# A change to a kernel

A Trainium2 kernel in Tile. Each change is traced through the code before it is run; then its result is given, and at the end why.

## The inputs

The reference program's inputs, by name, type and shape:

~~~text
L0_attn_x: float32 [16, 256, 128]
L0_attn_Wq: float32 [128, 128]
L0_attn_Wk: float32 [128, 128]
L0_attn_Wv: float32 [128, 128]
L0_attn_Wbeta: float32 [64, 128]
L0_attn_bbeta: float32 [64]
L0_attn_Wmix: float32 [64, 128]
L0_attn_bmix: float32 [64]
L0_attn_Wout: float32 [128, 128]
L0_attn_bout: float32 [128]
L0_attn_ln_g: float32 [128]
L0_attn_ln_b: float32 [128]
L0_ffn_Wr: float32 [8, 128]
L0_ffn_W1: float32 [8, 128, 512]
L0_ffn_b1: float32 [8, 512]
L0_ffn_W2: float32 [8, 512, 128]
L0_ffn_b2: float32 [8, 128]
L0_ffn_fw1: float32 [128, 512]
L0_ffn_fb1: float32 [512]
L0_ffn_fw2: float32 [512, 128]
L0_ffn_fb2: float32 [128]
L1_attn_decay: float32 [16]
L1_attn_Wq: float32 [128, 128]
L1_attn_Wv: float32 [128, 128]
L1_attn_Wg: float32 [128, 128]
L1_attn_Wo: float32 [128, 128]
L1_attn_ln_gamma: float32 [128]
L1_attn_ln_beta: float32 [128]
L1_ffn_wqkv: float32 [2, 128, 1536]
L1_ffn_q_scale: float32 [2, 64]
L1_ffn_k_scale: float32 [2, 64]
L1_ffn_wo: float32 [2, 512, 128]
L1_ffn_ln_g: float32 [2, 128]
L1_ffn_ln_b: float32 [2, 128]
L1_ffn_w1: float32 [2, 128, 682]
L1_ffn_b1: float32 [2, 682]
L1_ffn_w2: float32 [2, 341, 128]
L1_ffn_b2: float32 [2, 128]
~~~

## The kernel

This version passes the check below. Parts that the changes do not touch are left out, as marked.

~~~python
from contextlib import ExitStack
import numpy as np
import concourse.bass as bass
import concourse.tile as tile
from concourse import mybir
from concourse._compat import with_exitstack
F32 = mybir.dt.float32
BF16 = mybir.dt.bfloat16
U32 = mybir.dt.uint32
I32 = mybir.dt.int32
AF = mybir.ActivationFunctionType
ALU = mybir.AluOpType
AX = mybir.AxisListType
PSUM = bass.MemoryType.PSUM
P = 128
BATCH = 16
SEQ = 256
D = 128
TOK = BATCH * SEQ
NT = TOK // P
BW = 512
NB = TOK // BW
LN_EPS = 1e-5
NH0, HD0 = 32, 4
BMIN, BMAX = 0.85, 0.9995
DEN_EPS = 1e-6
NE = 8
INTER = 512
NIC = INTER // P
CAP = max(int(1.25 * (TOK * 2 / NE)), 4)
SLOTS = NE * CAP
NOWHERE = 2 * SLOTS
NH1, HD1 = 16, 8
DEPTH = 2
HEADS, DH = 8, 64
WIN = 64
INNER = HEADS * DH
HID = int(D * 4 * 2 / 3)
QK_SCALE = 8.0
NEG = -1e30
FCH = [(0, 128), (128, 128), (256, HID - 256)]
# ... lines 42 to 49 stand in the diff
    return at, n
def _tables():
    f4 = np.float32
    at, n = _layout()
    c = np.zeros((P, n), f4)
    def put(name, a):
        lo, width = at[name]
        c[: a.shape[0], lo : lo + width] = a
    put("ident", np.eye(P, dtype=f4))
    p = np.arange(P)
    same = (p[:, None] // HD0) == (p[None, :] // HD0)
    put("sel", np.concatenate([(same & (p[None, :] % HD0 == cc)) for cc in range(HD0)], 1).astype(f4))
    put("blk", same.astype(f4))
    put("behind", -(p[:, None] > p[None, :]).astype(f4))
    put("rep4", (np.arange(NH0)[:, None] == p[None, :] // HD0).astype(f4))
    put("rep8", (np.arange(NH1)[:, None] == p[None, :] // HD1).astype(f4))
    half = HD0 // 2
    inv = (f4(1.0) / f4(10000.0) ** (np.arange(half, dtype=f4) / f4(half))).astype(f4)
    ang = (np.arange(SEQ, dtype=f4)[:, None] * inv[None, :]).astype(f4)
    cos, sin = np.cos(ang).astype(f4), np.sin(ang).astype(f4)
# ... lines 70 to 72 left out
    hi = np.arange(0, DH, 2, dtype=f4)
# ... lines 74 to 79 left out
    scale = (base[None, :] ** power[:, None]).astype(f4)
    scale = np.concatenate([scale, scale], 1)
    cos, sin = np.cos(fr).astype(f4), np.sin(fr).astype(f4)
    sin = np.concatenate([-sin[:, : DH // 2], sin[:, DH // 2 :]], 1)
    tab = np.stack([cos * scale * f4(QK_SCALE), sin * scale * f4(QK_SCALE), cos / scale, sin / scale])
    put("xpos", tab.reshape(4, 2, P, DH).transpose(2, 0, 1, 3).reshape(P, -1).astype(f4))
    put("desc", np.tile(np.arange(NE, 0, -1, dtype=f4), (P, 1)))
# ... lines 87 to 94 left out
    a = np.concatenate([np.eye(P)] + 4 * [m0] + 4 * [m1], 1)
    return a.astype(ml_dtypes.bfloat16)
@with_exitstack
def tile_kernel(ctx: ExitStack, tc: tile.TileContext, i: dict, out: bass.AP, last: int = 4):
    nc = tc.nc
    pe, dve, act, pool = nc.tensor, nc.vector, nc.scalar, nc.gpsimd
    def mm(o, lhsT, rhs, start=True, stop=True):
        pe.matmul(o, lhsT, rhs, start=start, stop=stop)
    const = ctx.enter_context(tc.tile_pool(name="const", bufs=1))
# ... lines 104 to 122 stand in the diff
    nat["L0_attn_Wbeta"] = load_square("L0_attn_Wbeta", 2 * NH0)
    nat["L0_attn_Wmix"] = load_square("L0_attn_Wmix", 2 * NH0)
# ... lines 125 to 138 stand in the diff
    nc.sync.dma_start(out=fw1, in_=i["L0_ffn_fw1"])
    fw2 = mw.tile([P, NIC, D], F32, name="fw2")
    nc.sync.dma_start(out=fw2, in_=i["L0_ffn_fw2"].rearrange("(c p) d -> p c d", p=P))
    w1 = mw.tile([P, NE, INTER], F32, name="w1")
    w2 = mw.tile([P, NE, NIC, D], F32, name="w2")
    for e in range(NE):
        nc.sync.dma_start(out=w1[:, e, :], in_=i["L0_ffn_W1"][e])
        nc.sync.dma_start(out=w2[:, e, :, :], in_=i["L0_ffn_W2"][e].rearrange("(c p) d -> p c d", p=P))
    brow = mw.tile([(NE + 1) * NIC, P], F32, name="brow")
    act.dma_start(out=brow[0 : NE * NIC, :], in_=i["L0_ffn_b1"].rearrange("e (c p) -> (e c) p", p=P))
    act.dma_start(out=brow[NE * NIC :, :], in_=i["L0_ffn_fb1"].rearrange("(c p) -> c p", p=P))
    b2row = mw.tile([NE + 1, D], F32, name="b2row")
    act.dma_start(out=b2row[0:NE, :], in_=i["L0_ffn_b2"])
# ... lines 152 to 161 stand in the diff
    for l in range(DEPTH):
        r = 2 + 8 * l
        act.dma_start(out=vrow[r : r + 1, :], in_=i["L1_ffn_ln_g"][l : l + 1, :])
        act.dma_start(out=vrow[r + 1 : r + 2, :], in_=i["L1_ffn_ln_b"][l : l + 1, :])
        for part in range(2):
            for ci, (lo, w) in enumerate(FCH):
                q = r + 2 + 3 * part + ci
                act.dma_start(
                    out=vrow[q : q + 1, 0:w],
                    in_=i["L1_ffn_b1"][l : l + 1, part * HID + lo : part * HID + lo + w],
                )
    eps = const.tile([P, 1], F32, name="eps")
    pool.memset(eps, LN_EPS)
    deneps = const.tile([P, 1], F32, name="deneps")
    pool.memset(deneps, DEN_EPS)
    halfc = const.tile([P, 1], F32, name="halfc")
    pool.memset(halfc, 0.5)
    ones = const.tile([P, P], F32, name="ones")
    pool.memset(ones, 1.0)
    xs = tc.dram_tile([SLOTS, D], F32, name="xs")
    ys = tc.dram_tile([SLOTS, D], F32, name="ys")
    zeros = mw.tile([P, 8 * D], F32, name="zeros")
    pool.memset(zeros, 0.0)
    for lo in range(0, SLOTS, 8 * P):
# ... lines 186 to 188 left out
    def stats(mv, n, *parts):
        st = small.tile([P, len(parts), 6], F32, tag="bnst", name="bnst", bufs=4)
        for q, a in enumerate(parts):
            dve.bn_stats(st[:, q, :], a)
        dve.bn_aggr(mv[:, n, :], st.rearrange("p a b -> p (a b)"))
    def rstd(mv, n=NT):
        r = small.tile([P, n], F32, tag="rstd", name="rstd")
        act.activation(r, mv[:, :, 1], AF.Sqrt, bias=eps)
        dve.reciprocal(r, r)
        return r
    def normalize(eng, o, a, mv, r, n):
        eng.tensor_scalar(o, a, mv[:, n, 0:1], r[:, n : n + 1], ALU.subtract, ALU.mult)
    def transposed(ps, name, n=P):
        t = ps.tile([P, BW], F32, tag="tr", name="wtr")
        pe.transpose(t[:, :n], nat[name], ident[:n, :n])
        return t[:, :n]
    with ExitStack() as c:
        ap = c.enter_context(tc.tile_pool(name="a_big", bufs=1))
        wk = c.enter_context(tc.tile_pool(name="a_wk", bufs=2))
        pp = c.enter_context(tc.tile_pool(name="a_pp", bufs=3, space=PSUM))
        nd = c.enter_context(tc.tile_pool(name="a_nd", bufs=3, space=PSUM))
        tr = c.enter_context(tc.tile_pool(name="a_tr", bufs=2, space=PSUM))
        wt = {}
        def new_w(name):
            wt[name] = ap.tile([P, P], F32, name="w_" + name)
            return wt[name]
        for name, key in (("L0_attn_Wq", "q"), ("L0_attn_Wk", "k")):
# ... lines 216 to 245 left out
        t = tr.tile([P, BW], F32, tag="tr", name="btr")
# ... lines 247 to 249 left out
        mv = ap.tile([P, NT, 2], F32, name="mv")
# ... lines 251 to 257 left out
        sel = con("sel").rearrange("p (c q) -> p c q", c=HD0)
        def wtile(tag, bufs=2):
            return wk.tile([P, BW], F32, tag=tag, name=tag, bufs=bufs)
        mv2 = ap.tile([P, NT, 2], F32, name="mv2")
        def front(b):
            pt = tr.tile([P, BW], F32, tag="tr", name="ht")
# ... lines 264 to 267 left out
            hT = wtile("hT")
            act.copy(hT, pt)
            def proj(w):
                o = pp.tile([P, BW], F32, tag="pp", name="pp")
                mm(o, wt[w], hT)
                return o
            def feature(key):
                ps, pr = proj(key), proj(key + "r")
# ... lines 276 to 302 left out
        def back(b, beta, pk, pq, kv, th):
            ys = []
            for m in range(2):
# ... lines 306 to 322 left out
                ys.append(rd)
            pool.tensor_tensor(ys[0], ys[0], ys[1], ALU.add)
            po = tr.tile([P, BW], F32, tag="tr", name="po")
            for j in range(4):
                n = 4 * b + j
                js = slice(j * P, (j + 1) * P)
                mm(po[:, js], ys[0][:, js], wt["o"], stop=False)
                mm(po[:, js], ones[0:1, :], bout, start=False)
                dve.tensor_tensor(h[:, n, :], h[:, n, :], po[:, js], ALU.add)
                stats(mv2, n, h[:, n, :])
        made = front(0)
        for b in range(NB):
            ahead = front(b + 1) if b + 1 < NB else None
            back(b, *made)
            made = ahead
        r = rstd(mv2)
        for n in range(NT):
            normalize(dve, h[:, n, :], h[:, n, :], mv2, r, n)
# ... lines 341 to 353 stand in the diff
    wo = dw.tile([P, DEPTH, INNER // P, D], F32, name="wo")
    fa = dw.tile([P, DEPTH, 2 * HID], F32, name="fa")
    nc.sync.dma_start(out=fa, in_=i["L1_ffn_w1"].rearrange("l p o -> p l o"))
    fb = dw.tile([P, DEPTH, 3, D], F32, name="fb")
    for l in range(DEPTH):
        nc.sync.dma_start(out=wo[:, l], in_=i["L1_ffn_wo"][l].rearrange("(c p) d -> p c d", p=P))
        for ci, (lo, w) in enumerate(FCH):
            nc.sync.dma_start(out=fb[:w, l, ci, :], in_=i["L1_ffn_w2"][l, lo : lo + w, :])
    fb2 = dw.tile([P, DEPTH, D], F32, name="fb2")
    for l in range(DEPTH):
        act.dma_start(out=fb2[:, l, :], in_=i["L1_ffn_b2"][l].partition_broadcast(P))
    qks = dw.tile([P, DEPTH, 2, DH], F32, name="qks")
    for l in range(DEPTH):
        act.dma_start(out=qks[:, l, 0, :], in_=i["L1_ffn_q_scale"][l].partition_broadcast(P))
        act.dma_start(out=qks[:, l, 1, :], in_=i["L1_ffn_k_scale"][l].partition_broadcast(P))
    maskb = dw.tile([P, P + 8 * P], BF16, name="maskb")
    act.dma_start(out=maskb, in_=i["masks"])
    with ExitStack() as c:
        ap = c.enter_context(tc.tile_pool(name="b_big", bufs=1))
        wk = c.enter_context(tc.tile_pool(name="b_wk", bufs=2))
        tr = c.enter_context(tc.tile_pool(name="b_tr", bufs=2, space=PSUM))
        ph = c.enter_context(tc.tile_pool(name="b_ph", bufs=4, space=PSUM))
        py = c.enter_context(tc.tile_pool(name="b_py", bufs=2, space=PSUM))
        wr = ap.tile([P, NE], F32, name="wr")
        act.copy(wr, transposed(tr, "L0_ffn_Wr", NE))
        nb1 = (NE + 1) * NIC
        t = tr.tile([P, BW], F32, tag="tr", name="b1t")
# ... lines 381 to 386 stand in the diff
        r = rstd(mv)
        hT = ap.tile([P, NT, P], F32, name="hT")
        hn = ap.tile([P, NT, D], F32, name="hn")
        lg = ap.tile([P, NT, NE], F32, name="lg")
        for b in range(NB):
            pt = tr.tile([P, BW], F32, tag="tr", name="ht")
            for j in range(4):
                n = 4 * b + j
                normalize(dve, hn[:, n, :], x[:, n, :], mv, r, n)
                pe.transpose(pt[:, j * P : (j + 1) * P], hn[:, n, :], ident)
            act.copy(hT[:, 4 * b : 4 * b + 4, :].rearrange("p n t -> p (n t)"), pt)
            pl = tr.tile([P, BW], F32, tag="tr", name="pl")
            for j in range(4):
                mm(pl[:, j * NE : (j + 1) * NE], hT[:, 4 * b + j, :], wr)
            dve.tensor_copy(lg[:, 4 * b : 4 * b + 4, :].rearrange("p n e -> p (n e)"), pl[:, : 4 * NE])
        def ffn(src, width, wa, bias0, wb, use):
            hid = wk.tile([P, NIC, BW], F32, tag="hid", name="hid")
# ... lines 404 to 409 left out
            t = py.tile([P, BW], F32, tag="py", name="py")
# ... lines 411 to 415 left out
        def rt(tag, shape=S3, dtype=F32):
            return ap.tile(shape, dtype, name="r_" + tag)
        def bc(a):
            return a.unsqueeze(2).to_broadcast(S3)
        desc = con("desc").unsqueeze(1).to_broadcast(S3)
# ... lines 421 to 447 left out
        for e in range(NE):
            el = wk.tile([P, NT], F32, tag="el", name="el")
            dve.tensor_tensor(el, match[:, :, e], ok, ALU.mult)
            pos = tr.tile([P, BW], F32, tag="tr", name="pos")
            mm(pos[:, 0:NT], con("behind"), el)
            mm(pos[:, NT : 2 * NT], ones, el)
            run = wk.tile([P, NT], F32, tag="run", name="run")
            dve.tensor_tensor_scan(run, ones[:, 0:NT], pos[:, NT : 2 * NT], 0.0, ALU.mult, ALU.add)
            dve.tensor_tensor(run, run, pos[:, 0:NT], ALU.add)
            over = wk.tile([P, NT], F32, tag="over", name="over")
# ... lines 458 to 460 left out
            dve.scalar_tensor_tensor(
                place[:, :, e], run, float(e * CAP - 1 - NOWHERE), el, ALU.add, ALU.mult
            )
        into, outof = [], []
        for k in range(2):
            dve.tensor_tensor(t8, oh[k], place, ALU.mult)
            mi = rt(f"sl{k}", [P, NT])
            dve.tensor_reduce(mi, t8, AX.X, ALU.add)
# ... lines 469 to 475 stand in the diff
        for n in range(NT):
            for k in range(2):
                sent.append(pool.indirect_dma_start(
                    out=xs, out_offset=bass.IndirectOffsetOnAxis(ap=into[k][:, n : n + 1], axis=0),
                    in_=hn[:, n, :], in_offset=None, bounds_check=SLOTS - 1, oob_is_err=False,
                ))
        for k, s in enumerate(sent):
            tc.declare_no_dep(s.ins, group="sent", reason="rows of slots that differ")
# ... lines 484 to 490 stand in the diff
        dve.tensor_tensor(sh[1], e2, sh[0], ALU.mult)
        w9 = rt("w9", [P, NT, NE + 1])
        dve.tensor_tensor(oh[0], oh[0], bc(sh[0]), ALU.mult)
        dve.tensor_tensor(oh[1], oh[1], bc(sh[1]), ALU.mult)
        dve.tensor_tensor(w9[:, :, 0:NE], oh[0], oh[1], ALU.add)
        dve.tensor_scalar(w9[:, :, NE], ok, -1.0, 1.0, ALU.mult, ALU.add)
        for b in range(NB):
            tw = tr.tile([P, BW], F32, tag="tr", name="wT")
            for j in range(4):
                pe.transpose(tw[: NE + 1, j * P : (j + 1) * P], w9[:, 4 * b + j, :], ident)
            wT = wk.tile([NE + 1, BW], F32, tag="wT", name="wT")
            act.copy(wT, tw[: NE + 1, :])
            t2 = tr.tile([P, BW], F32, tag="tr", name="bw")
            for j in range(4):
                mm(t2[:, j * P : (j + 1) * P], wT[:, j * P : (j + 1) * P], b2row)
            xb = x[:, 4 * b : 4 * b + 4, :].rearrange("p n d -> p (n d)")
            dve.tensor_tensor(xb, xb, t2, ALU.add)
# ... lines 508 to 513 left out
            ffn(hT[:, 4 * b : 4 * b + 4, :].rearrange("p n t -> p (n t)"), BW, fw1, NE * NIC, fw2, add_fallback)
        for e in range(NE):
            for lo in range(0, CAP, BW):
                width = min(BW, CAP - lo)
                rows = slice(e * CAP + lo, e * CAP + lo + width)
                xe = wk.tile([P, 4, D], F32, tag="xe", name="xe", bufs=4)
                ld = nc.sync.dma_start(
                    out=xe[:, 0 : width // P, :], in_=xs[rows, :].rearrange("(j p) d -> p j d", p=P)
                )
                pt = tr.tile([P, BW], F32, tag="tr", name="et")
                for j in range(width // P):
                    pe.transpose(pt[:, j * P : (j + 1) * P], xe[:, j, :], ident)
                xT = wk.tile([P, BW], F32, tag="xT", name="xT", bufs=3)
                dve.tensor_copy(xT[:, :width], pt[:, :width])
                def keep(t, rows=rows, width=width):
                    ye = wk.tile([P, BW], F32, tag="ye", name="ye", bufs=3)
                    dve.tensor_copy(ye[:, :width], t)
                    nc.sync.dma_start(
                        out=ys[rows, :].rearrange("(j p) d -> p j d", p=P),
# ... lines 533 to 623 stand in the diff
        pm = c.enter_context(tc.tile_pool(name="d_pm", bufs=4, space=PSUM))
        pq = c.enter_context(tc.tile_pool(name="d_pq", bufs=2, space=PSUM))
        pS = c.enter_context(tc.tile_pool(name="d_ps", bufs=2, space=PSUM))
        def bank():
            return pm.tile([P, BW], F32, tag="pm", name="pm")
        def bank2():
            return pq.tile([P, BW], F32, tag="pq", name="pq")
        def powered(o, a, lo, first):
            dve.tensor_scalar(o, a, lo, None, first)
            pool.tensor_tensor(o, o, mhalf.to_broadcast(list(o.shape)), ALU.pow)
        mhalf = ap.tile([P, 1], F32, name="mhalf")
        pool.memset(mhalf, -0.5)
# ... lines 636 to 681 stand in the diff
            def __init__(self, l, n):
                self.l, self.n, self.a = l, n, n % 2
            def project(self):
# ... lines 685 to 691 stand in the diff
                for k in (1, 0):
                    ps = bank2()
                    mm(ps, hTs[l, b][:, j * P : (j + 1) * P], wqkv[:, l, k * INNER : (k + 1) * INNER])
                    sq = wk.tile([P, INNER], F32, tag="sq", name="sq")
                    act.activation(sq, ps, AF.Square)
                    t2 = wk.tile([P, INNER], F32, tag="t2", name="t2", bufs=3)
                    act.copy(t2, ps)
                    wide = lambda a: a.unsqueeze(1).to_broadcast([P, HEADS, DH])
                    dve.tensor_tensor(heads(rot[:, k, :]), heads(ps), wide(tabs[l][:, 2 * k, a, :]), ALU.mult)
                    dve.tensor_reduce(ss[:, j, k, :], heads(sq), AX.X, ALU.add)
                    pool.tensor_tensor(heads(t2), heads(t2), wide(tabs[l][:, 2 * k + 1, a, :]), ALU.mult)
                    halves = lambda a: a.rearrange("p (h z d) -> p h z d", z=2, d=H2)
                    pool.tensor_tensor(halves(rot[:, k, :]), halves(rot[:, k, :]), halves(t2)[:, :, ::-1, :], ALU.add)
            def root(self):
# ... lines 706 to 709 left out
                y = wk.tile([P, n], F32, tag="rn", name="rn")
                t = wk.tile([P, n], F32, tag="nt", name="nt", bufs=1)
# ... lines 712 to 720 left out
            def values(self):
                l, n, a = self.l, self.n, self.a
                ps = bank()
# ... lines 724 to 737 left out
            def turn(self):
# ... lines 739 to 743 left out
                for k in (1, 0):
                    ps = bank()
# ... lines 746 to 749 left out
            def scores(self):
# ... lines 751 to 753 left out
                for q in range(2):
                    S.append(pS.tile([P, 4, P], F32, tag="S", name="S"))
                    mm(S[q].rearrange("p h t -> p (h t)"), identb, mk, stop=False)
                for hp in range(HEADS // 2):
                    for w in range(2):
                        for q in range(2):
                            rows = slice(q * DH, (q + 1) * DH)
                            lo = a * P + w * DH - DH
# ... lines 762 to 777 left out
            def flip(self):
                self.pT = []
                for q in range(2):
                    ps = bank()
# ... lines 782 to 786 left out
            def finish(self):
# ... lines 788 to 790 left out
                for q in range(2):
                    for hp in range(4):
                        for w in range(2):
                            ws = slice(w * DH, (w + 1) * DH)
                            mm(av[q][ws, hp, :], self.pT[q][:, hp, ws], vs_[l, n][w][:, 2 * hp + q, :])
                rc = wk.tile([P, 2, 4, 1], F32, tag="rc", name="rc", bufs=3)
                for q in range(2):
                    dve.reciprocal(rc[:, q], av[q][:, :, DH : DH + 1])
                    dve.tensor_tensor(o[:, :, q, :], av[q][:, :, 0:DH], rc[:, q].to_broadcast([P, 4, DH]), ALU.mult)
            def back(self):
                ps = bank()
                for ci in range(INNER // P):
                    pe.transpose(ps[:, ci * P : (ci + 1) * P], self.o[:, ci].rearrange("p q d -> p (q d)"), ident)
                self.oT = wk.tile([P, INNER], F32, tag="oT", name="oT")
                act.copy(self.oT, ps)
            def outward(self):
                l, n = self.l, self.n
                ps = bank()
                for ci in range(INNER // P):
                    mm(ps[:, :D], self.oT[:, ci * P : (ci + 1) * P], wo[:, l, ci, :], start=ci == 0, stop=ci == INNER // P - 1)
                dve.tensor_tensor(u[:, n, :], u[:, n, :], ps[:, :D], ALU.add)
                if n % 2:
                    q = n // 2
# ... lines 814 to 819 stand in the diff
                self.ns = range(4 * b, 4 * b + 4)
            def measure(self, part):
                for n in self.ns[2 * part : 2 * part + 2]:
                    stats(mv, n, u[:, n, 0:DH], up[:, n, :])
                if part:
                    powered(rs[:, 4 * self.b : 4 * self.b + 4], mv[:, 4 * self.b : 4 * self.b + 4, 1], LN_EPS, ALU.add)
            def rows(self):
                bs = slice(self.ns[0], self.ns[0] + 4)
                dve.scalar_tensor_tensor(nm[:, bs], mv[:, bs, 0], -1.0, rs[:, bs], ALU.mult, ALU.mult)
                self.hn = []
                for n in self.ns:
                    hn = wk.tile([P, D], F32, tag="hn", name="hn", bufs=4)
                    for o, a in ((hn[:, 0:DH], u[:, n, 0:DH]), (hn[:, DH:D], up[:, n, :])):
                        act.activation(o, a, AF.Identity, bias=nm[:, n : n + 1], scale=rs[:, n : n + 1])
                    self.hn.append(hn)
            def columns(self):
                vc = self.vc
                pt = bank()
                for j in range(4):
                    pe.transpose(pt[:, j * P : (j + 1) * P], self.hn[j], ident)
                self.hT = wk.tile([P, BW], F32, tag="hT2", name="hT2", bufs=1)
                act.activation(self.hT, pt, AF.Identity, bias=cols[:, vc + 1 : vc + 2], scale=cols[:, vc : vc + 1])
                ub = u[:, self.ns[0] : self.ns[0] + 4, :]
                pool.tensor_tensor(ub, ub, fb2[:, self.l, :].unsqueeze(1).to_broadcast([P, 4, D]), ALU.add)
# ... lines 844 to 851 left out
            def hidden(self):
                self.hid = wk.tile([P, 3, BW], F32, tag="hid", name="hid", bufs=1)
                for ci, (lo, w) in enumerate(FCH):
                    pa = bank2() if ci < 2 else bank()
                    mm(pa[:w], fa[:, self.l, lo : lo + w], self.hT)
                    dve.scalar_tensor_tensor(
                        self.hid[:w, ci, :], pa[:w], cols[:w, self.vc + 2 + ci : self.vc + 3 + ci], self.ge[ci][:w],
                        ALU.add, ALU.mult,
                    )
            def close(self):
                l, b = self.l, self.b
                po = bank()
                for j in range(4):
                    js = slice(j * P, (j + 1) * P)
                    for ci, (lo, w) in enumerate(FCH):
                        mm(po[:, js], self.hid[:w, ci, js], fb[:w, l, ci, :], start=ci == 0, stop=ci == 2)
                ub = u[:, 4 * b : 4 * b + 4, :].rearrange("p n d -> p (n d)")
                dve.tensor_tensor(ub, ub, po, ALU.add)
                if l == DEPTH - 1:
                    xb = x[:, 4 * b : 4 * b + 4, :].rearrange("p n d -> p (n d)")
                    pool.tensor_tensor(xb, xb, ub, ALU.add)
                    nc.sync.dma_start(
                        out=out.rearrange("b (a p) d -> p (b a) d", p=P)[:, 4 * b : 4 * b + 4, :],
                        in_=x[:, 4 * b : 4 * b + 4, :],
                    )
# ... lines 877 to 895 stand in the diff
                do("raised", 0)
# ... lines 897 to 902 stand in the diff
                feed("gates", 9)
                feed("hidden", 10)
# ... lines 905 to 910 stand in the diff
    "L0_attn_bmix", "L0_attn_Wout", "L0_attn_bout", "L0_attn_ln_g", "L0_attn_ln_b", "L0_ffn_Wr", "L0_ffn_W1",
    "L0_ffn_b1", "L0_ffn_W2", "L0_ffn_b2", "L0_ffn_fw1", "L0_ffn_fb1", "L0_ffn_fw2", "L0_ffn_fb2",
    "L1_attn_decay", "L1_attn_Wq", "L1_attn_Wv", "L1_attn_Wg", "L1_attn_Wo", "L1_attn_ln_gamma",
    "L1_attn_ln_beta", "L1_ffn_wqkv", "L1_ffn_q_scale", "L1_ffn_k_scale", "L1_ffn_wo", "L1_ffn_ln_g",
    "L1_ffn_ln_b", "L1_ffn_w1", "L1_ffn_b1", "L1_ffn_w2", "L1_ffn_b2",
]
def _build(inputs, last=4):
    import concourse.bacc as bacc
    nc = bacc.Bacc("TRN2", target_bir_lowering=False, num_devices=1)
    arrays, args = {}, {}
    given = {n: np.ascontiguousarray(inputs[n]) for n in _INS} | {"consts": _tables(), "masks": _masks()}
    for name, a in given.items():
        arrays[f"in_{name}_dram"] = a
        args[name] = nc.dram_tensor(f"in_{name}_dram", a.shape, mybir.dt.from_np(a.dtype), kind="ExternalInput").ap()
    out = nc.dram_tensor("out_0_dram", (BATCH, SEQ, D), F32, kind="ExternalOutput").ap()
    with tile.TileContext(nc) as tc:
        tile_kernel(tc, args, out, last)
# ... lines 928 to 933 left out
~~~

## The check

Each version is built for the chip and then run in the instruction-level simulator with its race detector on. The run must end, and the outputs must be finite and agree with the reference within bounds. A version can fail by a data race, a semaphore race, a deadlock, NaN or inf, wrong values, a read of memory that it has not written, or a refusal by the build. The simulator fills memory that was never written with NaN and refuses most reads of bytes that still belong to an earlier tile. Tile gives a tile its slot at its first write; tiles of one tag take their slots in the order in which the code first writes them, while other ready work may be reordered; a deadlock over slots is found when the kernel is built.

## Change 1, to the kernel above

~~~diff
--- before.py
+++ after.py
@@ -42,8 +42,8 @@
 def _layout():
     at, n = {}, 0
     for name, width in (
-        ("ident", P), ("sel", 4 * P), ("blk", P), ("behind", P), ("rep4", P), ("rep8", P),
-        ("cos", SEQ), ("sin", SEQ), ("xpos", 4 * 2 * DH), ("desc", NE),
+        ("ident", P), ("sel", 4 * P), ("blk", P), ("rep4", P), ("cos", SEQ), ("sin", SEQ),
+        ("behind", P), ("rep8", P), ("xpos", 4 * 2 * DH), ("desc", NE),
     ):
         at[name] = (n, width)
         n += width
@@ -104,19 +104,27 @@
     small = ctx.enter_context(tc.tile_pool(name="small", bufs=2))
     moe = ExitStack()
     mw = moe.enter_context(tc.tile_pool(name="b_w", bufs=1, side="right"))
+    first = ExitStack()
+    aw = first.enter_context(tc.tile_pool(name="a_w", bufs=1))
     at, ncf = _layout()
-    cf = const.tile([P, ncf], F32, name="cf")
+    na, nb = at["sel"][0], at["behind"][0]
+    cf = [
+        (0, const.tile([P, na], F32, name="cf")),
+        (na, aw.tile([P, nb - na], F32, name="cfa")),
+        (nb, mw.tile([P, ncf - nb], F32, name="cfb")),
+    ]
     x = const.tile([P, NT, D], F32, name="x")
     xin = i["L0_attn_x"].rearrange("b (a p) d -> p (b a) d", p=P)
     nc.sync.dma_start(out=x[:, 0:4, :], in_=xin[:, 0:4, :])
-    act.dma_start(out=cf[:, 0 : at["cos"][0]], in_=i["consts"][:, 0 : at["cos"][0]])
-    act.dma_start(out=cf[:, at["cos"][0] :], in_=i["consts"][:, at["cos"][0] :])
+    for lo, t in cf:
+        act.dma_start(out=t, in_=i["consts"][:, lo : lo + t.shape[1]])
     def con(name, rows=P):
         lo, width = at[name]
-        return cf[:rows, lo : lo + width]
+        at0, t = [g for g in cf if g[0] <= lo][-1]
+        return t[:rows, lo - at0 : lo - at0 + width]
     ident = con("ident")
     def load_square(name, rows=P):
-        t = const.tile([rows, D], F32, name="n_" + name)
+        t = (aw if name.startswith("L0_attn") else mw).tile([rows, D], F32, name="n_" + name)
         nc.sync.dma_start(out=t, in_=i[name])
         return t
     nat = {n: load_square(n) for n in ("L0_attn_Wq", "L0_attn_Wk", "L0_attn_Wv")}
@@ -125,14 +133,14 @@
     nat["L0_attn_Wout"] = load_square("L0_attn_Wout")
     for g in range(1, NB):
         nc.sync.dma_start(out=x[:, 4 * g : 4 * g + 4, :], in_=xin[:, 4 * g : 4 * g + 4, :])
-    bm = const.tile([NH0, 2, 2], F32, name="bm")
+    bm = aw.tile([NH0, 2, 2], F32, name="bm")
     act.dma_start(out=bm[:, 0, :], in_=i["L0_attn_bbeta"].rearrange("(h m) -> h m", m=2))
     act.dma_start(out=bm[:, 1, :], in_=i["L0_attn_bmix"].rearrange("(h m) -> h m", m=2))
-    bout = const.tile([1, D], F32, name="bout")
+    bout = aw.tile([1, D], F32, name="bout")
     act.dma_start(out=bout, in_=i["L0_attn_bout"].unsqueeze(0))
-    g0 = const.tile([P, D], F32, name="g0")
+    g0 = aw.tile([P, D], F32, name="g0")
     act.dma_start(out=g0, in_=i["L0_attn_ln_g"].partition_broadcast(P))
-    b0 = const.tile([P, D], F32, name="b0")
+    b0 = aw.tile([P, D], F32, name="b0")
     act.dma_start(out=b0, in_=i["L0_attn_ln_b"].partition_broadcast(P))
     nat["L0_ffn_Wr"] = load_square("L0_ffn_Wr", NE)
     fw1 = mw.tile([P, INTER], F32, name="fw1")
@@ -152,10 +160,10 @@
     act.dma_start(out=b2row[NE : NE + 1, :], in_=i["L0_ffn_fb2"].unsqueeze(0))
     for n in ("L1_attn_Wq", "L1_attn_Wv", "L1_attn_Wg", "L1_attn_Wo"):
         nat[n] = load_square(n)
-    dec = const.tile([NH1, 1], F32, name="dec")
+    dec = mw.tile([NH1, 1], F32, name="dec")
     act.dma_start(out=dec, in_=i["L1_attn_decay"].unsqueeze(1))
     NV = 2 + 8 * DEPTH
-    vrow = const.tile([NV, P], F32, name="vrow")
+    vrow = mw.tile([NV, P], F32, name="vrow")
     pool.memset(vrow, 0.0)
     act.dma_start(out=vrow[0:1, :], in_=i["L1_attn_ln_gamma"].unsqueeze(0))
     act.dma_start(out=vrow[1:2, :], in_=i["L1_attn_ln_beta"].unsqueeze(0))
@@ -341,13 +349,7 @@
             pool.tensor_tensor(h[:, n, :], h[:, n, :], g0, ALU.mult)
             pool.tensor_tensor(x[:, n, :], x[:, n, :], b0, ALU.add)
             dve.tensor_tensor(x[:, n, :], x[:, n, :], h[:, n, :], ALU.add)
-    def store():
-        o = out.rearrange("b (a p) d -> p (b a) d", p=P)
-        for g in range(NB):
-            nc.sync.dma_start(out=o[:, 4 * g : 4 * g + 4, :], in_=x[:, 4 * g : 4 * g + 4, :])
-    if last == 1:
-        moe.close()
-        return store()
+    first.close()
     dw = ctx.enter_context(tc.tile_pool(name="d_w", bufs=1))
     wqkv = dw.tile([P, DEPTH, 3 * INNER], F32, name="wqkv")
     nc.sync.dma_start(out=wqkv, in_=i["L1_ffn_wqkv"].rearrange("l p o -> p l o"))
@@ -381,6 +383,41 @@
         pe.transpose(t[:, :nb1], brow, ident[:nb1, :nb1])
         b1c = ap.tile([P, nb1], F32, name="b1c")
         act.copy(b1c, t[:, :nb1])
+        cols = dw.tile([P, NV], F32, name="cols")
+        t = tr.tile([P, BW], F32, tag="tr", name="vt")
+        pe.transpose(t[:, :NV], vrow, ident[:NV, :NV])
+        act.copy(cols, t[:, :NV])
+        cw = {}
+        for key in ("q", "v", "g", "o"):
+            cw[key] = dw.tile([P, P], F32, name="c_" + key)
+            act.activation(
+                cw[key], transposed(tr, "L1_attn_W" + key), AF.Identity, scale=0.5 if key == "o" else 1.0
+            )
+        t = tr.tile([P, BW], F32, tag="tr", name="dt")
+        mm(t[:, 0:1], con("rep8", NH1), dec)
+        lamc = dw.tile([P, 1], F32, name="lamc")
+        dve.tensor_copy(lamc, t[:, 0:1])
+        lam = dw.tile([P, 2, SEQ], F32, name="lam")
+        for q in range(2):
+            for z in range(2):
+                dve.tensor_scalar(lam[:, q, z * P : (z + 1) * P], ones, lamc, None, ALU.mult)
+        pool.memset(lam[:, :, 0:1], 0.0)
+        lamf = lam.rearrange("p s t -> p (s t)")
+        H2 = DH // 2
+        xpos = con("xpos").rearrange("p (k a d) -> p k a d", k=4, a=2)
+        tabs = []
+        for l in range(DEPTH):
+            tb = dw.tile([P, 4, 2, DH], F32, name=f"tabs{l}")
+            tabs.append(tb)
+            for k in range(2):
+                sc = qks[:, l, k, :]
+                dve.tensor_tensor(tb[:, 2 * k], xpos[:, 2 * k], sc.unsqueeze(1).to_broadcast([P, 2, DH]), ALU.mult)
+                for z in range(2):
+                    lo, hi = z * H2, (1 - z) * H2
+                    dve.tensor_tensor(
+                        tb[:, 2 * k + 1, :, hi : hi + H2], xpos[:, 2 * k + 1, :, lo : lo + H2],
+                        sc[:, hi : hi + H2].unsqueeze(1).to_broadcast([P, 2, H2]), ALU.mult,
+                    )
         mv = ap.tile([P, NT, 2], F32, name="mv")
         for n in range(NT):
             stats(mv, n, x[:, n, :])
@@ -469,7 +506,7 @@
             idx = rt(f"into{k}", [P, NT], U32)
             dve.tensor_scalar(idx, mi, float(NOWHERE), None, ALU.add)
             into.append(idx)
-            idx = rt(f"outof{k}", [P, NT], U32)
+            idx = dw.tile([P, NT], U32, name=f"outof{k}")
             dve.tensor_scalar(idx, mi, float(NOWHERE), float(SLOTS - 1), ALU.add, ALU.min)
             outof.append(idx)
         sent = []
@@ -484,7 +521,7 @@
             tc.add_to_no_dep_group("sent", s.ins)
         e2 = rt("e2", [P, NT])
         act.activation(e2, m1, AF.Exp)
-        sh = [rt("s1", [P, NT]), rt("s2", [P, NT])]
+        sh = [dw.tile([P, NT], F32, name=f"share{k}") for k in range(2)]
         dve.tensor_scalar(sh[0], e2, 1.0, None, ALU.add)
         dve.reciprocal(sh[0], sh[0])
         dve.tensor_tensor(sh[0], sh[0], ok, ALU.mult)
@@ -533,91 +570,7 @@
                         in_=ye[:, :width].rearrange("p (j d) -> p j d", d=D),
                     )
                 ffn(xT[:, :width], width, w1[:, e, :], e * NIC, w2[:, e, :, :], keep)
-        for n in range(NT):
-            for k in range(2):
-                g = wk.tile([P, D], F32, tag="g", name="g", bufs=8)
-                pool.indirect_dma_start(
-                    out=g, out_offset=None,
-                    in_=ys, in_offset=bass.IndirectOffsetOnAxis(ap=outof[k][:, n : n + 1], axis=0),
-                    bounds_check=SLOTS - 1, oob_is_err=False,
-                )
-                dve.scalar_tensor_tensor(
-                    x[:, n, :], g, sh[k][:, n : n + 1], x[:, n, :], ALU.mult, ALU.add
-                )
     moe.close()
-    if last == 2:
-        return store()
-    cols = dw.tile([P, NV], F32, name="cols")
-    with ExitStack() as c:
-        ap = c.enter_context(tc.tile_pool(name="c_big", bufs=1))
-        wk = c.enter_context(tc.tile_pool(name="c_wk", bufs=2))
-        tr = c.enter_context(tc.tile_pool(name="c_tr", bufs=4, space=PSUM))
-        pp = c.enter_context(tc.tile_pool(name="c_pp", bufs=4, space=PSUM))
-        t = tr.tile([P, BW], F32, tag="tr", name="vt")
-        pe.transpose(t[:, :NV], vrow, ident[:NV, :NV])
-        act.copy(cols, t[:, :NV])
-        wt = {}
-        for key in ("q", "v", "g", "o"):
-            wt[key] = ap.tile([P, P], F32, name="w_" + key)
-            act.copy(wt[key], transposed(tr, "L1_attn_W" + key))
-        t = tr.tile([P, BW], F32, tag="tr", name="dt")
-        mm(t[:, 0:1], con("rep8", NH1), dec)
-        lamc = ap.tile([P, 1], F32, name="lamc")
-        dve.tensor_copy(lamc, t[:, 0:1])
-        lam = ap.tile([P, 2, SEQ], F32, name="lam")
-        for s in range(2):
-            dve.tensor_scalar(lam[:, s, 0:P], ones, lamc, None, ALU.mult)
-            dve.tensor_scalar(lam[:, s, P:SEQ], ones, lamc, None, ALU.mult)
-        pool.memset(lam[:, :, 0:1], 0.0)
-        lamf = lam.rearrange("p s t -> p (s t)")
-        mv = ap.tile([P, NT, 2], F32, name="mv")
-        for n in range(NT):
-            stats(mv, n, x[:, n, :])
-        r = rstd(mv)
-        y = ap.tile([P, NT, D], F32, name="y")
-        gT = ap.tile([P, NB, BW], F32, name="gT")
-        mv2 = ap.tile([P, NT, 2], F32, name="mv2")
-        for b in range(NB):
-            pt = tr.tile([P, BW], F32, tag="tr", name="ht")
-            for j in range(4):
-                n = 4 * b + j
-                hn = wk.tile([P, D], F32, tag="hn", name="hn", bufs=4)
-                normalize(dve, hn, x[:, n, :], mv, r, n)
-                pe.transpose(pt[:, j * P : (j + 1) * P], hn, ident)
-            hT = wk.tile([P, BW], F32, tag="hT", name="hT")
-            act.copy(hT, pt)
-            ps = {}
-            for key in ("v", "q", "g"):
-                ps[key] = pp.tile([P, BW], F32, tag="pp", name="pp")
-                mm(ps[key], wt[key], hT)
-            act.activation(gT[:, b, :], ps["g"], AF.Silu)
-            st = wk.tile([P, BW], F32, tag="st", name="st")
-            dve.tensor_tensor_scan(st, lamf, ps["v"], 0.0, ALU.mult, ALU.add)
-            dve.tensor_tensor(st, st, ps["q"], ALU.mult)
-            pt = tr.tile([P, BW], F32, tag="tr", name="yt")
-            for j in range(4):
-                pe.transpose(pt[:, j * P : (j + 1) * P], st[:, j * P : (j + 1) * P], ident)
-            act.copy(y[:, 4 * b : 4 * b + 4, :].rearrange("p n d -> p (n d)"), pt)
-            for j in range(4):
-                stats(mv2, 4 * b + j, y[:, 4 * b + j, :])
-        r = rstd(mv2)
-        for b in range(NB):
-            pt = tr.tile([P, BW], F32, tag="tr", name="nt")
-            for j in range(4):
-                n = 4 * b + j
-                normalize(pool, y[:, n, :], y[:, n, :], mv2, r, n)
-                pe.transpose(pt[:, j * P : (j + 1) * P], y[:, n, :], ident)
-            yT = wk.tile([P, BW], F32, tag="yT", name="yT")
-            act.activation(yT, pt, AF.Identity, bias=cols[:, 1:2], scale=cols[:, 0:1])
-            pool.tensor_tensor(yT, yT, gT[:, b, :], ALU.mult)
-            po = pp.tile([P, BW], F32, tag="pp", name="po")
-            for j in range(4):
-                js = slice(j * P, (j + 1) * P)
-                mm(po[:, js], yT[:, js], wt["o"])
-            xb = x[:, 4 * b : 4 * b + 4, :].rearrange("p n d -> p (n d)")
-            dve.tensor_tensor(xb, xb, po, ALU.add)
-    if last == 3:
-        return store()
     with ExitStack() as c:
         ap = c.enter_context(tc.tile_pool(name="d_big", bufs=1))
         wk = c.enter_context(tc.tile_pool(name="d_wk", bufs=2))
@@ -636,46 +589,13 @@
         u = ap.tile([P, NT, D], F32, name="u")
         mv = ap.tile([P, NT, 2], F32, name="mv")
         rs = ap.tile([P, NT], F32, name="rs")
-        for b in range(NB):
-            ts = range(4 * b, 4 * b + 4)
-            for n in ts:
-                stats(mv, n, x[:, n, :])
-            powered(rs[:, 4 * b : 4 * b + 4], mv[:, 4 * b : 4 * b + 4, 1], LN_EPS, ALU.add)
-            for n in ts:
-                normalize(dve if n % 2 else pool, u[:, n, :], x[:, n, :], mv, rs, n)
         up = ap.tile([P, NT, DH], F32, name="up")
         upv = up.rearrange("p (b a) d -> p b a d", a=2)
         uv = u.rearrange("p (b a) d -> p b a d", a=2)
         pool.memset(upv[0:1, :, 0, :], 0.0)
         identb = maskb[:, 0:P]
-        xpos = con("xpos").rearrange("p (k a d) -> p k a d", k=4, a=2)
-        H2 = DH // 2
         heads = lambda a: a.rearrange("p (h d) -> p h d", d=DH)
-        tabs = []
-        for l in range(DEPTH):
-            tb = ap.tile([P, 4, 2, DH], F32, name=f"tabs{l}")
-            tabs.append(tb)
-            for k in range(2):
-                sc = qks[:, l, k, :]
-                dve.tensor_tensor(tb[:, 2 * k], xpos[:, 2 * k], sc.unsqueeze(1).to_broadcast([P, 2, DH]), ALU.mult)
-                for z in range(2):
-                    lo, hi = z * H2, (1 - z) * H2
-                    dve.tensor_tensor(
-                        tb[:, 2 * k + 1, :, hi : hi + H2], xpos[:, 2 * k + 1, :, lo : lo + H2],
-                        sc[:, hi : hi + H2].unsqueeze(1).to_broadcast([P, 2, H2]), ALU.mult,
-                    )
         hTs, kTs, vs_, sums, norms = {}, {}, {}, {}, {}
-        def columns(b):
-            pt = bank()
-            for j in range(4):
-                pe.transpose(pt[:, j * P : (j + 1) * P], u[:, 4 * b + j, :], ident)
-            hT = wk.tile([P, BW], F32, tag="hT", name="hT")
-            act.copy(hT[0:DH, :], pt[0:DH, :])
-            hs = hT[DH:P, :].rearrange("p (s t) -> p s t", t=SEQ)
-            ps = pt[DH:P, :].rearrange("p (s t) -> p s t", t=SEQ)
-            pool.memset(hs[:, :, 0:1], 0.0)
-            act.copy(hs[:, :, 1:SEQ], ps[:, :, 0 : SEQ - 1])
-            return hT
         magic = ap.tile([P, 1], F32, name="magic")
         pool.memset(magic, float(0x5F3759DF))
         class Tile:
@@ -685,7 +605,6 @@
                 l, n, a = self.l, self.n, self.a
                 b, j = n // 4, n % 4
                 if j == 0:
-                    hTs[l, b] = columns(b)
                     sums[l, b] = wk.tile([P, 4 * 2 * HEADS], F32, tag="ss", name="ss")
                 self.rot = rot = wk.tile([P, 2, INNER], F32, tag="rot", name="rot", bufs=6)
                 ss = sums[l, b].rearrange("p (j k h) -> p j k h", j=4, k=2)
@@ -814,6 +733,103 @@
                     nc.sync.dma_start(out=upv[1:113, q], in_=uv[0:112, q, :, DH:D])
                     nc.sync.dma_start(out=upv[113:128, q], in_=uv[112:127, q, :, DH:D])
                     nc.sync.dma_start(out=upv[0:1, q, 1, :], in_=uv[127:128, q, 0, DH:D])
+        def columns(l, b):
+            pt = bank()
+            for j in range(4):
+                pe.transpose(pt[:, j * P : (j + 1) * P], u[:, 4 * b + j, :], ident)
+            hTs[l, b] = hT = wk.tile([P, BW], F32, tag="hT", name="hT")
+            act.copy(hT[0:DH, :], pt[0:DH, :])
+            hs = hT[DH:P, :].rearrange("p (s t) -> p s t", t=SEQ)
+            ps = pt[DH:P, :].rearrange("p (s t) -> p s t", t=SEQ)
+            pool.memset(hs[:, :, 0:1], 0.0)
+            act.copy(hs[:, :, 1:SEQ], ps[:, :, 0 : SEQ - 1])
+        class Row:
+            def __init__(self, n):
+                self.n = n
+            def fetch(self):
+                self.g = []
+                for k in range(2):
+                    g = wk.tile([P, D], F32, tag="g", name="g", bufs=4)
+                    pool.indirect_dma_start(
+                        out=g, out_offset=None,
+                        in_=ys, in_offset=bass.IndirectOffsetOnAxis(ap=outof[k][:, self.n : self.n + 1], axis=0),
+                        bounds_check=SLOTS - 1, oob_is_err=False,
+                    )
+                    self.g.append(g)
+            def add(self):
+                for k in range(2):
+                    dve.scalar_tensor_tensor(
+                        x[:, self.n, :], self.g[k], sh[k][:, self.n : self.n + 1], x[:, self.n, :], ALU.mult, ALU.add
+                    )
+        class Decay:
+            def __init__(self, b):
+                self.b, self.ns = b, range(4 * b, 4 * b + 4)
+                self.bs = slice(4 * b, 4 * b + 4)
+            def spread(self, src):
+                self.mv = wk.tile([P, 4, 2], F32, tag="cmv", name="cmv")
+                self.rs = wk.tile([P, 4], F32, tag="crs", name="crs")
+                for j in range(4):
+                    stats(self.mv, j, src(j))
+                powered(self.rs, self.mv[:, :, 1], LN_EPS, ALU.add)
+            def rows(self, src, dst):
+                nm = wk.tile([P, 4], F32, tag="cnm", name="cnm")
+                dve.scalar_tensor_tensor(nm, self.mv[:, :, 0], -1.0, self.rs, ALU.mult, ALU.mult)
+                for j in range(4):
+                    act.activation(dst(j), src(j), AF.Identity, bias=nm[:, j : j + 1], scale=self.rs[:, j : j + 1])
+            def x_row(self, j):
+                return x[:, self.ns[j], :]
+            def y_row(self, j):
+                return self.y[:, j * P : (j + 1) * P]
+            def u_row(self, j):
+                return u[:, self.ns[j], :]
+            def measure_x(self):
+                self.spread(self.x_row)
+            def rows_x(self):
+                self.y = wk.tile([P, BW], F32, tag="cy", name="cy")
+                self.rows(self.x_row, self.y_row)
+            def turn_x(self):
+                pt = bank()
+                for j in range(4):
+                    pe.transpose(pt[:, j * P : (j + 1) * P], self.y_row(j), ident)
+                self.cT = wk.tile([P, BW], F32, tag="cT", name="cT", bufs=1)
+                act.copy(self.cT, pt)
+            def decay(self):
+                ps = {}
+                for key in ("v", "g", "q"):
+                    ps[key] = bank()
+                    mm(ps[key], cw[key], self.cT)
+                st = self.st = wk.tile([P, BW], F32, tag="st", name="st", bufs=1)
+                dve.tensor_tensor_scan(st, lamf, ps["v"], 0.0, ALU.mult, ALU.add)
+                self.gate = wk.tile([P, BW], F32, tag="gate", name="gate", bufs=1)
+                act.activation(self.gate, ps["g"], AF.Tanh, scale=0.5)
+                dve.scalar_tensor_tensor(self.gate, self.gate, 1.0, ps["g"], ALU.add, ALU.mult)
+                dve.tensor_tensor(st, st, ps["q"], ALU.mult)
+            def turn_y(self):
+                pt = bank()
+                for j in range(4):
+                    pe.transpose(pt[:, j * P : (j + 1) * P], self.st[:, j * P : (j + 1) * P], ident)
+                self.y = wk.tile([P, BW], F32, tag="cy", name="cy")
+                act.copy(self.y, pt)
+            def measure_y(self):
+                self.spread(self.y_row)
+            def rows_y(self):
+                self.rows(self.y_row, self.y_row)
+            def gated(self):
+                pt = bank()
+                for j in range(4):
+                    pe.transpose(pt[:, j * P : (j + 1) * P], self.y_row(j), ident)
+                self.st = wk.tile([P, BW], F32, tag="st", name="st", bufs=1)
+                act.activation(self.st, pt, AF.Identity, bias=cols[:, 1:2], scale=cols[:, 0:1])
+                pool.tensor_tensor(self.st, self.st, self.gate, ALU.mult)
+            def project(self):
+                po = bank()
+                for j in range(4):
+                    js = slice(j * P, (j + 1) * P)
+                    mm(po[:, js], self.st[:, js], cw["o"])
+                xb = x[:, self.bs, :].rearrange("p n d -> p (n d)")
+                dve.tensor_tensor(xb, xb, po, ALU.add)
+            def rows_u(self):
+                self.rows(self.x_row, self.u_row)
         class Feed:
             def __init__(self, l, b):
                 self.l, self.b, self.vc = l, b, 2 + 8 * l
@@ -877,19 +893,31 @@
         nm = ap.tile([P, NT], F32, name="nm")
         tiles = [Tile(l, n) for l in range(DEPTH) for n in range(NT)]
         feeds = [Feed(l, b) for l in range(DEPTH) for b in range(NB)]
+        decays = [Decay(b) for b in range(NB)]
+        fetched = [Row(n) for n in range(NT)]
         N = len(tiles)
         with tc.manual_schedule():
-            for t in range(-6, N + 9):
-                def do(step, lag):
-                    if 0 <= t + lag < N:
-                        getattr(tiles[t + lag], step)()
-                def feed(step, lag, *part):
+            for t in range(-22, N + 9):
+                def do(step, lag, of=tiles):
+                    if 0 <= t + lag < len(of):
+                        getattr(of[t + lag], step)()
+                def by_block(of, step, lag, *part):
                     q, r = divmod(t - lag, 4)
-                    if r == 0 and 0 <= q < len(feeds):
-                        getattr(feeds[q], step)(*part)
+                    if r == 0 and 0 <= q < len(of):
+                        getattr(of[q], step)(*part)
+                def feed(*a):
+                    by_block(feeds, *a)
+                def dec(*a):
+                    by_block(decays, *a)
                 do("scores", 0)
                 do("back", -2)
                 feed("columns", 9)
+                dec("turn_x", -14)
+                dec("turn_y", -13)
+                dec("gated", -11)
+                q, r = divmod(t + 7, 4)
+                if r == 0 and 0 <= q < DEPTH * NB:
+                    columns(q // NB, q % NB)
                 do("lower", 0)
                 do("project", 6)
                 do("flip", -1)
@@ -897,6 +925,15 @@
                 do("outward", -2)
                 do("turn", 2)
                 do("values", 3)
+                do("add", 20, fetched)
+                dec("measure_x", -16)
+                dec("rows_x", -15)
+                dec("decay", -14)
+                dec("measure_y", -13)
+                dec("rows_y", -12)
+                dec("project", -10)
+                dec("measure_x", -9)
+                dec("rows_u", -8)
                 feed("measure", 4, 0)
                 feed("measure", 7, 1)
                 feed("rows", 8)
@@ -905,6 +942,7 @@
                 feed("close", 11)
                 do("root", 6)
                 do("unit", 3)
+                do("fetch", 22, fetched)
                 do("finish", -1)
 _INS = [
     "L0_attn_x", "L0_attn_Wq", "L0_attn_Wk", "L0_attn_Wv", "L0_attn_Wbeta", "L0_attn_bbeta", "L0_attn_Wmix",
~~~

### Trace

1. The diff, hunk by hunk.
 - `_layout`: reorders the constants; new order ident, sel, blk, rep4, cos, sin, behind, rep8, xpos, desc.
 - Head: new pool `a_w` (`first`); `cf` becomes three tiles in `const`, `aw` and `mw`; `con` picks one; `load_square` picks `aw` or `mw`.
 - `bm`, `bout`, `g0`, `b0` go to `aw`; `dec`, `vrow` to `mw`.
 - `store` and the `last` exits go; `first.close()` appears.
 - Phase b gains `cols`, `cw`, `lamc`, `lam`, `tabs` in `dw`, with PSUM tag `tr`.
 - `outof` and `sh` go to `dw`.
 - The gather loop and phase c are deleted; their work becomes `Row` and `Decay`, with tags `g`, `cmv`, `crs`, `cnm`, `cy`, `cT`, `st`, `gate` and PSUM tag `pm`.
 - `columns(l, b)` leaves `Tile.project`.
 - The manual schedule starts at t = -22 and gains calls.

2. Do the constant slices still match? `na` = 128. `nb` = 128 + 512 + 128 + 128 + 256 + 256 = 1408. The last tile is 128 + 128 + 512 + 8 = 776 columns wide. `con("behind")` has lo = 1408, and `[g for g in cf if g[0] <= lo][-1]` gives the third tile at offset 0. `con("rep8")` gives offset 128. No name straddles a boundary, and `put` uses the same `at`. The slices match.

3. Is a moved tile read after its pool closes? `behind`, `desc`, `rep8`, `xpos`, `vrow`, `dec` and the L1 squares are read in phase b, before `moe.close()`. `g0` and `b0` are read at the end of phase a, before `first.close()`. The tiles that phase d needs (`cols`, `cw`, `lam`, `tabs`, `outof`, `sh`) are in `dw`. `H2` is still a local of the function. Lines left out could read others; nothing printed does.

4. Are the new setup values right? `cw["o"]` carries 0.5; the gate is (tanh(g/2) + 1) * g, which is twice silu(g). The halves cancel the doubling. `lam` is filled from `ones`, and its column 0 of each sequence is cleared, as before. Operands are legal: GpSimd reads `st`, `gate` and SBUF rows only, and `powered` works on `crs` in SBUF. The PSUM inputs in `decay` are one per Vector instruction.

5. Are the gathers in time? `fetch` of row n is at t = n - 22 and `add` at t = n - 20. At t = -20, `add` of row 0 comes before `fetch` of row 2. Tag `g` has 4 slots: rows 1 and 2 hold them afterwards. Row 31 is added at t = 11. Block b's `measure_x` is at 4b - 16, and its last row is added at 4b + 3 - 20 = 4b - 17. The rows are there first.

6. Does the chain of one block run in order? For block 0: measure_x -16, rows_x -15, turn_x and decay -14, turn_y and measure_y -13, rows_y -12, gated -11, project -10, measure_x -9, rows_u -8, `columns(0, 0)` at -7 from `divmod(t + 7, 4)`, and tile 0's `project` at -6. For layer 1, block 7: layer 0's feed `close` of block 7 at 28 + 11 = 39, and `columns(1, 7)` at 60 - 7 = 53. Tag `hT`, 2 slots: block b+2 is written at 4b + 1, and the last printed use of block b is `values` of tile 4b + 3 at t = 4b. The data order holds.

7. Is `st`, with one slot, safe? `gated(b)` writes it at 4b - 11 and `project(b)` reads it on TensorE at 4b - 10. In that same trip `dec("decay", -14)` runs for b+1 and comes earlier in the code. So the Vector scan of b+1 waits for the TensorE matmuls of `project(b)`. On TensorE those follow the three matmuls of `decay`, which take three `pm` banks; `po` takes the fourth, last held by an earlier tile whose readers precede the scan. TensorE can therefore get there without the scan, per engine. It is a stall across engines, with no cycle shown.

8. `cy`, 2 slots: `rows_x(b+1)` writes at 4b - 11, and `gated(b)`, the last reader of the y tile, stands earlier in that trip. It closes. `gate`, 1 slot: written at 4b - 14, last read at 4b - 11, next written at 4b - 10. `cT`: written and read at 4b - 14.

9. How many `cmv` tiles live at once? `self.mv = wk.tile([P, 4, 2], F32, tag="cmv", name="cmv")` names no `bufs`, so `d_wk` gives 2. Each is written by `stats` in `spread` and last read in `rows` by `dve.scalar_tensor_tensor(nm, self.mv[:, :, 0], ...)`. First writes:
 - t = -16: block 0, x; read at -15.
 - t = -13: block 0, y; read at -12.
 - t = -12: `measure_x` of block 1 precedes `rows_y` of block 0. Two live, two slots; it fits. Block 0's y is read later in the trip, block 1's x at -11.
 - t = -9: `measure_y` of block 1 (4 - 13) and the second `measure_x` of block 0 (0 - 9). Two live.
 - t = -8: `dec("measure_x", -16)` fires for block 2, as (-8 + 16) / 4 = 2. This is a third tile.

10. Has either of the two been freed by then? Block 1's y is read by `dec("rows_y", -12)` at t = -8 ((-8 + 12) / 4 = 1), and block 0's u measure by `dec("rows_u", -8)` at t = -8. Both lines stand after `dec("measure_x", -16)` in the loop body. So `bn_aggr` of block 2 needs a slot that is released only by a `scalar_tensor_tensor` further on.

11. Can another engine break this? The write (`bn_aggr`) and the freeing read are both Vector instructions. The Trainium skill's PSUM page states that Vector queues are strict FIFO; if the written order is kept when the instructions are ordered, the later read cannot pass the blocked write. The block is traced inside `with tc.manual_schedule():`, which by its name keeps the written order; its inner rules are not printed. Unlike step 7, the wait closes on one queue.

12. `crs` has the same pattern: 2 slots, written in `powered` and read in `rows`, by the Vector engine and by ScalarE's activations. It would need a third slot in the same trip. `cnm` is written and read within one `rows` call, so two suffice.

13. Space: phase c's 16 KiB `y` and 16 KiB `gT` are gone, and the `dw` growth is about 9 KiB beside phase b. The total cannot be formed from the printed lines.

14. Weighing: the values and data orders trace cleanly, and no unordered access appeared. The fault foreseen is `cmv` at t = -8: three live tiles over two slots, with the freeing reads behind the write on the Vector queue. It is met when slots are assigned, before any value exists. The doubt left is whether the manual schedule might move `rows_y` forward. The forecast is a deadlock found at the build.

Verdict before the run: it deadlocks (chance of passing: 8 in 100).

### Result

The version deadlocked.

~~~text
DeadlockException: Deadlock detected!
Tile cmv_4043 (needed by I-4047, InstBNStatsAggregate from kernel.py::201) is waiting for a slot of tag 'cmv' (without tag= or offset=, a tile's tag is its name) of pool 'd_wk' (bufs=2); all of that tag's slots are held by cmv_4001, cmv_4017.
If the tiles on a line above must be live at the same time, raise bufs= for their tag or give some of them another tag.
  line 969, in kernel: nc, arrays = _build(inputs)
  line 964, in _build: with tile.TileContext(nc) as tc:
~~~

## Trying a fix

Steps 9 to 11 found this fault. At t = -8 `cmv_4043` is block 2's tile; the holders `cmv_4001` and `cmv_4017` are the two written at t = -9, which fill both slots of `d_wk`. Step 12 names `crs` as the same slip, so both tags need three slots.

~~~diff
--- before.py
+++ after.py
@@ -767,6 +767,6 @@
                 self.bs = slice(4 * b, 4 * b + 4)
             def spread(self, src):
-                self.mv = wk.tile([P, 4, 2], F32, tag="cmv", name="cmv")
-                self.rs = wk.tile([P, 4], F32, tag="crs", name="crs")
+                self.mv = wk.tile([P, 4, 2], F32, tag="cmv", name="cmv", bufs=3)
+                self.rs = wk.tile([P, 4], F32, tag="crs", name="crs", bufs=3)
                 for j in range(4):
                     stats(self.mv, j, src(j))
~~~

Three slots hold block 2's x measure beside block 1's y and block 0's u measure. `rows_y` and `rows_u` free two in that trip and `rows_x` the third in the next, before two more are written at t = -5. The extra slots carry 8 and 4 values per partition. The remaining risk is a fault hidden behind this one, such as `st` or the `pm` banks; the `st` wait at t = -10 was not reported, which favours a pass. Chance of passing: 84 in 100.

The patched version passed the check.

The pass confirms three slots on `cmv` and `crs` as sufficient; the patched version was not run on a chip. The patch cures the fault: it adds room, no ordering, and keeps the overlap of the blocks, at the price of one more small slot per tag. The part on `crs` rests on the count, since no run tested it alone. `cnm` needed no change, and `st` passed with `bufs=1`.

## Why change 1 failed

The deciding rule: a tag needs a slot for every tile still to be read when the next is first written, and one for that next tile, if the freeing reads stand behind that write on one in-order queue or depend on an instruction that does. The loop body, traced under `tc.manual_schedule()`, gives the order of the Vector engine's instructions. Before the change, phase c held the means and variances of all blocks in two whole tiles, `mv` and `mv2`, so these needed no slot that is reused between blocks.

On a chip. The build stops while the instructions are being ordered, so no program exists and nothing reaches a chip.

The trace in hindsight. The forecast was right. Steps 9 and 10 decided it. Step 11 rested on the name of `manual_schedule`, whose rules are not printed; the result supports it.

Step 6 is false in "the last printed use of block b is `values`": the lines of `values` that could read it are left out, and the last printed read of `hTs[l, b]` is in `Tile.project`, at t = 4b - 3 for tile 4b + 3 of layer 0.

Step 7 left `st` as a stall without a cycle. The patched version passed with `st` still at `bufs=1`, which confirms that. Step 12's second shortage, `crs`, is real by the count, and the patched version removes it; no run showed it alone.

To carry over. When a software-pipelined loop is written under a manual schedule, list for each tag every write and last read per trip across all blocks, and count the tiles live at each first write. Where the freeing read stands later on the same in-order queue as the write, or waits through other engines for something that does, a missing slot is a deadlock and no mere stall.
